# A change to a kernel

A Trainium2 kernel in raw Bass for eight cores. Each change is traced through the code before it is run; then its result is given, and at the end why.

## The inputs

From the reference program:

~~~python
kernel_name = 'mk_macaron_d1_jaxref_4096_70c49c'
~~~

The reference program's inputs, by name, type and shape, before any split over the cores:

~~~text
L0_attn_x: float32 [2, 4096, 4096]
L0_attn_Wq: float32 [4096, 4096]
L0_attn_Wk: float32 [128, 4096]
L0_attn_Wv: float32 [128, 4096]
L0_attn_Wo: float32 [4096, 4096]
L0_ffn_W_base: float32 [4096, 4096]
L0_ffn_b_base: float32 [4096]
L0_ffn_W_router: float32 [8, 4096]
L0_ffn_A: float32 [8, 16, 4096]
L0_ffn_B: float32 [8, 4096, 16]
~~~

## The kernel

This version passes the check below. Parts that the changes do not touch are left out, as marked.

~~~python
import numpy as np
import concourse.bass as bass
import concourse.mybir as mybir
from concourse.bass_utils import run_bass_kernel_spmd
from contextlib import ExitStack
F32 = mybir.dt.float32
BF16 = mybir.dt.bfloat16
AX = mybir.AxisListType
ALU = mybir.AluOpType
ACT = mybir.ActivationFunctionType
D = 4096
NC = 32
H = 32
DH = 128
OWN = 1024
EXT = 1536
NKC = EXT // 128
SCALE = 1.0 / float(np.sqrt(128.0))
EPS = 1e-5
AW = 56784
def resh(ap, shape):
    names = [chr(97 + i) for i in range(len(shape))]
    return ap.rearrange("p (" + " ".join(names) + ") -> p " + " ".join(names),
                        **{n: s for n, s in zip(names, shape)})
class Region:
    def __init__(self, t, off, words):
        self.t, self.off, self.end = t, off, off + words
    def f32(self, words, shape=None):
        o = self.off
        self.off += words
        assert self.off <= self.end, (self.off, self.end)
        ap = self.t[:, o:o + words]
        return resh(ap, shape) if shape else ap
    def bf16(self, n, shape=None):
        ap = self.f32((n + 1) // 2).bitcast(BF16)
        return resh(ap, shape) if shape else ap
    def sub(self, words):
        o = self.off
        self.off += words
        assert self.off <= self.end, (self.off, self.end)
        return Region(self.t, o, words)
    def again(self):
        return Region(self.t, self.off, self.end - self.off)
def program(T):
    nc = bass.Bass("TRN2", target_bir_lowering=False, dynamic_dma_scratch_size=2048)
    dt = lambda n, s, d=F32, k="ExternalInput": nc.dram_tensor(n, s, d, kind=k).ap()
# ... lines 47 to 56 left out
    bb_h = dt("bb", [128, NC])
    cos_h = dt("cosx", [3, 128, 512])
    sin_h = dt("sinx", [3, 128, 512])
    a01_h = dt("a01", [128, 16])
    vm_h = dt("vm", [128, NKC])
# ... lines 62 to 66 left out
    E = ctx.enter_context
    arena = E(nc.sbuf_tensor("arena", [128, AW], F32))
    PS = E(nc.psum_tensor("PS", [128, 4096], F32))
# ... lines 70 to 74 left out
    XCR = [root.sub(8192) for _ in range(3)]
    OR = root.sub(16384)
    WR = [root.sub(2048) for _ in range(3)]
    SGR = root.sub(4096)
    KVR = root.sub(4096)
    xc = [r.again().bf16(NC * 512, (NC, 512)) for r in XCR]
    wring = [r.bf16(NC * 128, (NC, 128)) for r in WR]
    stg_r = SGR.again()
    stg = [stg_r.f32(2048) for _ in range(2)]
    idb = cst.bf16(128)
    onesb = cst.bf16(128)
# ... lines 86 to 110 left out
    o1 = OR.again()
    ring_r = o1.sub(4736)
    ring4 = [ring_r.again().f32(4096)[:, k * 1024:(k + 1) * 1024] for k in range(4)]
    ring4 += [KVR.again().f32(4096)[:, k * 1024:(k + 1) * 1024] for k in range(4)]
    f_ar = ring_r.bf16(NC * 136, (NC, 136))
    xnt = [ring_r.bf16(D)]
    f1 = dict(ar=f_ar, acc1=o1.f32(1536), acc2=o1.f32(1536))
    bbr = o1.sub(2048)
    f1["bb"] = bbr.again().bf16(D)
    csr = [bbr.f32(512) for _ in range(4)]
    hwr = o1.sub(768)
    f1["hw"] = hwr.bf16(EXT)
    tpr = o1.sub(2048)
    xnt.append(tpr.again().bf16(D))
    tabh = [tpr.f32(512) for _ in range(2)]
    f1["tmp"] = [tpr.f32(512) for _ in range(2)]
    xsr = o1.sub(2048)
    f1["xs"] = [xsr.f32(512) for _ in range(4)]
    sqr = o1.sub(1024)
    f1["sqs"] = [sqr.again().f32(1024)[:, k * 512:(k + 1) * 512] for k in range(2)]
    vTb = [sqr.bf16(512) for _ in range(2)]
    OT = OR.again().bf16(2 * H * 512, (2, H, 512))
    x1r = XCR[1].again()
    f2 = dict(ar=x1r.bf16(NC * 136, (NC, 136)), bb=x1r.bf16(D),
              xs=[x1r.f32(512) for _ in range(4)], tmp=[x1r.f32(512) for _ in range(2)],
              hw=x1r.bf16(OWN))
    kv2 = KVR.again()
    f2.update(acc1=kv2.f32(1024), acc2=kv2.f32(1024), sqs=[kv2.f32(512) for _ in range(2)],
              rh=kv2.f32(1024))
    FF = {"f1": f1, "wo": f2, "f2": f2}
    kvr = KVR.again()
    krb = kvr.bf16(EXT)
    vext = kvr.bf16(NKC * 130, (NKC, 130))
    tab = [[kvr.f32(512) for _ in range(2)] for _ in range(2)]
    tab = {0: tab[0], 1: tab[1], 2: tabh}
    att = XCR[2].again()
    sgb = [att.bf16(3072) for _ in range(2)]
    rt1 = [att.f32(512) for _ in range(2)]
    rt2 = [att.f32(512) for _ in range(2)]
    qrb = [att.bf16(512) for _ in range(2)]
    utm = [att.f32(128) for _ in range(4)]
    obf = [att.bf16(128) for _ in range(8)]
    usm = [att.f32(16) for _ in range(2)]
    x2v = XCR[2].again().f32(8192)
    xbuf = [KVR.again().f32(4096), x2v[:, 0:4096], x2v[:, 4096:8192], SGR.again().f32(4096)]
    up0 = XCR[0].again().f32(8192)
    x2s = [up0[:, 4096 + k * 1024:4096 + (k + 1) * 1024] for k in range(4)]
    x2s += [x2v[:, k * 1024:(k + 1) * 1024] for k in range(8)]
    upo = OR.again().f32(8192)
    x2s += [upo[:, k * 1024:(k + 1) * 1024] for k in range(8)]
    xc3 = [xc[0], xc[2]]
    NAMES = ["cst", "setup", "cast", "rcopy", "pcopy", "hwcopy", "acczero",
             "moments", "sqrt", "normed", "turned", "mturn", "dmul", "hwt", "evac", "acc",
             "mlow", "mrcol", "mhwt", "mk", "mout", "mstat",
             "sq", "meanback", "varback", "ln", "rs1", "tables", "kvhalf", "krope", "vmul", "vdone",
             "mkv", "mvt", "c1v", "c1p", "mq", "rope", "qshift", "qmul", "qadd", "msc", "sig", "mav", "comb", "mtr", "ocopy",
             "c2v", "c2p"]
    NAMES += ["stg%d" % k for k in range(2)] + ["xa%d" % k for k in range(4)] + ["xb%d" % k for k in range(4)]
    NAMES += ["xs%d" % k for k in range(4)] + ["st%d" % k for k in range(4)]
    NAMES += ["rg%d" % k for k in range(8)] + ["ry%d" % k for k in range(20)] + ["cs%d" % k for k in range(2)]
    S = {n: E(nc.semaphore("s_" + n)) for n in NAMES}
    C = {n: 0 for n in NAMES}
    def up(name, key, by=1):
        C[name] += by
        T[name, key] = C[name]
        return S[name], by
    def at(name, key):
        return S[name], T.get((name, key), 1)
    TK, TV, TQ, TO, TF = 32, 33, 34, 66, 98
    halves = [(0, 0), (0, 1), (1, 0), (1, 1), ("wa", 0), ("wa", 1), (2, 0), (2, 1), ("bs", 0), ("bs", 1)]
    halves += [(k, hf) for k in range(3, TO + 7) for hf in range(2)] + [("wa2", 0), ("wa2", 1)]
    halves += [(TO + 7, 0), (TO + 7, 1), ("bs2", 0), ("bs2", 1)]
    halves += [(k, hf) for k in range(TO + 8, TF + 32) for hf in range(2)]
    HALF = {key: m for m, key in enumerate(halves)}
    def half_src(key):
        k, hf = key
        cols = slice(hf * 2048, (hf + 1) * 2048)
        if k in ("wa", "wa2"):
            return wa_h[:, cols]
        if k in ("bs", "bs2"):
            return bs_h[:, cols]
        if k < TK:
            return wb_h[k][:, cols]
        if k == TK:
            return wk_h[:, cols]
        if k == TV:
            return wv_h[:, cols]
        if k < TO:
            return wq_h[k - TQ][:, cols]
        if k < TF:
            return wo_h[k - TO][:, cols]
        return wb_h[k - TF][:, cols]
    def half_dst(key):
        k, hf = key
        ch = slice(hf * 16, (hf + 1) * 16)
        if k == "wa":
            return f1["ar"][:, ch, 0:128]
        if k == "wa2":
            return f2["ar"][:, ch, 0:128]
        if k == "bs":
            return resh(f1["bb"], (NC, 128))[:, ch, :]
        if k == "bs2":
            return resh(f2["bb"], (NC, 128))[:, ch, :]
        return wring[k % 3][:, ch, :]
# ... lines 215 to 222 left out
    EV = [("f1",) + p for p in order1] + [("wo",) + p for p in ordero] + [("f2",) + p for p in order2]
    EN = {key: n for n, key in enumerate(EV)}
    MM = [("f1",) + p for p in order1] + [("wo",) + p for p in ordero] + [("f2",) + p for p in prods2]
    MN = {key: n for n, key in enumerate(MM)}
    def bank_of(key):
        base = {"f1": 0, "wo": 96, "f2": 96}[key[0]]
        return (MN[key] - base) % 4
    def before_in_bank(key):
        n = MN[key] - 4
        return MM[n] if n >= 0 and (key[0] != "wo" or n >= 96) else None
    tile_last = {}
    for of in range(32):
        tile_last[of] = ("mk", ("f1", of, 2 if of < 29 else 1))
        tile_last[TO + of] = ("mout", ("wo", of, 1))
        tile_last[TF + of] = ("mk", ("f2", of, 1))
    tile_last[TK] = ("mkv", (1, 0))
    tile_last[TV] = ("mkv", (1, 1))
    for h in range(H):
        tile_last[TQ + h] = ("mq", 2 * h + 1)
    xslot = [0, 1, 2, 0, 1, 2, 0, 1, 2, 0, 3, 0]
    x1_seq = [(t, c) for t in (2, 0, 1) for c in range(0, NC, 2)]
    x1_slot = [n % 8 if n < 32 else n % 4 for n in range(48)]
    x1_after, nx = [], 8
    for n in range(48):
        x1_after.append([])
        while nx < 48 and nx - (8 if nx < 36 else 4) <= n:
            x1_after[n].append(nx)
            nx += 1
    x1_of = {}
    for n, (t, c) in enumerate(x1_seq):
        x1_of[(t, c)] = x1_of[(t, c + 1)] = n
    c1 = lambda n: "c1p" if n % 4 == 3 else "c1v"
    MB = {2: (6, 4), 0: (7, 5), 1: (6, 4)}
    x2_seq = [(t, c) for t in range(2) for c in range(0, NC, 2)]
    x2_slot = [n if n < 12 else 12 + (n - 12) % 8 for n in range(32)]
    x2_after, nx = [], 20
    for n in range(32):
# ... lines 260 to 264 left out
    for n, (t, c) in enumerate(x2_seq):
        x2_of[(t, c)] = x2_of[(t, c + 1)] = n
    c2 = lambda n: "c2p" if n % 4 == 3 else "c2v"
    MB2 = {0: (6, 4), 1: (7, 5)}
    NU = 2 * H
    SC_AT = [19, 21, 23, 25, 27, 29]
    SB = [(2,), (3,), (4,), (5,), (0, 1), (6, 7)]
    AV_AT = {14: 0, 16: 1}
    kv_bank = {2: (0, 1), 0: (2, 3), 1: (4, 5)}
    def ext_slot(e):
        return 8 + e if e < 2 else (e - 2 if e < 10 else e)
    def s_col(j, p):
        if 2 <= j <= 5:
            return (j - 2) * 512 + p * 128
        if j < 2:
            return 2048 + j * 256 + p * 128
        return 2560 + (j - 6) * 256 + (p - 2) * 128
    def sc_bank(u, k):
        return 2 + (6 * u + k) % 3
    def sync(sy):
        sy.dma_start(out=eyef, in_=eye_h).then_inc(*up("cst", 0, 16))
        sy.dma_start(out=bh, in_=bb_h).then_inc(*up("cst", 1, 16))
        sy.dma_start(out=vmf, in_=vm_h).then_inc(*up("cst", 2, 16))
        sy.dma_start(out=a01, in_=a01_h).then_inc(*up("cst", 3, 16))
        sy.dma_start(out=rst, in_=wr_h).then_inc(*up("cst", 4, 16))
        def half(*key):
            m = HALF[key]
            if m >= 2:
                sy.wait_ge(*at("cast", m - 2))
            if m in (10, 11):
                sy.wait_ge(*at("normed", 10))
            sy.dma_start(out=stg[m % 2], in_=half_src(key)).then_inc(*up("stg%d" % (m % 2), m, 16))
        def tile(k):
            half(k, 0)
            half(k, 1)
        def piece(i):
            k = xslot[i]
            if i == 10:
                sy.wait_ge(*at("cast", HALF[("bs", 1)]))
            earlier = [j for j in range(i) if xslot[j] == k]
            if earlier:
                sy.wait_ge(*at("normed", earlier[-1]))
            sy.dma_start(out=xbuf[k][:, 0:2048], in_=xp_h[i][:, 0:2048]).then_inc(*up("xa%d" % k, i, 16))
            sy.dma_start(out=xbuf[k][:, 2048:4096], in_=xp_h[i][:, 2048:4096]).then_inc(*up("xb%d" % k, i, 16))
        def residual(n):
            if n >= len(EV):
                return
            stage, of, t = EV[n]
            k = n % 4
            if stage == "wo" and n - 96 < 4:
                sy.wait_ge(*at("mq", NU - 1))
            elif n >= 4:
                sy.wait_ge(*at("st%d" % k, n - 4))
                before, before_of, _ = EV[n - 4]
                if before != "f2":
                    sy.wait_ge(*at("sq", n - 4))
                    if before_of < 29:
                        sy.wait_ge(*at("acc", ("a1", n - 4)))
            if stage == "f2":
                m = EN["wo", of, t]
                sy.wait_ge(*at("st%d" % (m % 4), m))
            src = {"f1": xr_h, "wo": x1h, "f2": x2h}[stage]
            sy.dma_start(out=FF[stage]["xs"][k], in_=src[t, of]).then_inc(*up("xs%d" % k, n, 16))
        def x1_load(n):
            t, c = x1_seq[n]
            k = x1_slot[n]
            earlier = [j for j in range(n) if x1_slot[j] == k]
            if earlier:
                sy.wait_ge(*at(c1(earlier[-1]), earlier[-1]))
            for of in (c, c + 1):
                m = EN["f1", of, t]
# ... lines 336 to 340 left out
            sy.dma_start(out=resh(ring4[k], (2, 512)), in_=x1h[t, c:c + 2].rearrange("c p n -> p c n")
                         ).then_inc(*up("rg%d" % k, n, 16))
        def x1_loads_behind(first, count):
            for n in range(first, first + count):
                for m in x1_after[n]:
                    x1_load(m)
# ... lines 347 to 362 left out
                residual(i - 5)
        for n in range(7, 10):
            residual(n)
        tile(3)
        for n in range(10, 13):
            residual(n)
        tile(4)
        tile(5)
        n = 13
        for of in range(3, 29):
            if of + 3 < 32:
                tile(of + 3)
            for t in range(3):
                residual(n)
                n += 1
                if of == 25:
                    for m in ((0, 1, 2, 3), (4, 5), (6, 7))[t]:
                        x1_load(m)
        def residual1(n):
            if n < 96:
                residual(n)
        tile(TK)
        residual1(91)
        residual1(92)
        residual1(93)
        x1_loads_behind(0, 2)
        residual1(94)
        x1_loads_behind(2, 5)
        residual1(95)
        x1_loads_behind(7, 5)
        x1_loads_behind(12, 4)
        tile(TV)
        x1_loads_behind(16, 5)
        tile(TQ)
        x1_loads_behind(21, 5)
        tile(TQ + 1)
        x1_loads_behind(26, 3)
        def table(t, j, earlier):
            sy.wait_ge(*at("mk", ("f1", 31, 1)))
            if earlier is not None:
                sy.wait_ge(*at("tables", (earlier, 1)))
            sy.dma_start(out=csr[2 * j], in_=cos_h[t]).then_inc(*up("cs%d" % j, (t, 0), 16))
            sy.dma_start(out=csr[2 * j + 1], in_=sin_h[t]).then_inc(*up("cs%d" % j, (t, 1), 16))
        table(2, 0, None)
        x1_loads_behind(29, 3)
        x1_loads_behind(32, 4)
        x1_loads_behind(36, 3)
        table(0, 1, None)
        x1_loads_behind(39, 4)
        x1_loads_behind(43, 5)
        table(1, 0, 2)
        for u in range(NU - 1):
            half(TQ + 2 + u // 2, u % 2)
        half(TO + 1, 1)
        tile(TO + 2)
        tile(TO + 3)
        for n in range(96, 101):
            residual(n)
        def x2_load(n):
            t, c = x2_seq[n]
            k = x2_slot[n]
            if n >= 20:
                sy.wait_ge(*at(c2(n - 8), n - 8))
            for of in (c, c + 1):
                m = EN["wo", of, t]
                sy.wait_ge(*at("st%d" % (m % 4), m))
            if n < 12:
                sy.wait_ge(*at("mtr", NU - 1))
                sy.wait_ge(*at("ocopy", NU - 1))
                sy.wait_ge(*at("comb", (NU - 1, 3)))
                sy.wait_ge(*at("qadd", NU - 1))
                sy.wait_ge(*at("mq", NU - 1))
            else:
                sy.wait_ge(*at("mout", ("wo", 31, 0)))
            sy.dma_start(out=resh(x2s[k], (2, 512)), in_=x2h[t, c:c + 2].rearrange("c p n -> p c n")
                         ).then_inc(*up("ry%d" % k, n, 16))
        def x2_loads_behind(first, count):
            for n in range(first, first + count):
                for m in x2_after[n]:
                    x2_load(m)
        def residualo(n):
            if n < 160:
                residual(n)
        n = 101
        for of in range(1, 29):
            if of > 1 and of not in (4, 5):
                tile(TO + of + 3)
            if of == 4:
# ... lines 451 to 504 left out
    def gpsimd(q):
# ... lines 506 to 508 left out
        def store(stage, of, t, sums=True):
            n = EN[stage, of, t]
            f = FF[stage]
            xs = f["xs"][n % 4]
            dst = {"f1": x1h, "wo": x2h, "f2": out_h}[stage]
            q.wait_ge(*at("evac", n))
            q.dma_start(out=dst[t, of], in_=xs).then_inc(*up("st%d" % (n % 4), n, 16))
            if sums:
                a1 = f["acc1"][:, tk(t)]
                a2 = f["acc2"][:, tk(t)]
                if (stage, t) in last_sum:
                    q.wait_ge(*at("acc", ("a2", last_sum[stage, t])))
                q.tensor_tensor(a1, a1, xs, ALU.add).then_inc(*up("acc", ("a1", n)))
                q.wait_ge(*at("sq", n))
                q.tensor_tensor(a2, a2, f["sqs"][n % 2], ALU.add).then_inc(*up("acc", ("a2", n)))
                last_sum[stage, t] = n
        for t in range(3):
            for of in range(3):
                store("f1", of, t)
        for of in range(3, 29):
            for t in range(3):
                store("f1", of, t)
        def center1(first, count):
            for n in range(first, first + count):
                if n % 4 == 3:
                    t, c = x1_seq[n]
                    q.wait_ge(*at("rg%d" % x1_slot[n], n))
                    q.wait_ge(*at("meanback", ("f1", t)))
                    q.wait_ge(*at("mk", ("f1", 31, t)))
                    q.tensor_tensor(xc[t][:, c:c + 2, :], resh(ring4[x1_slot[n]], (2, 512)),
                                    f1["acc1"][:, tk(t)].unsqueeze(1).broadcast_to([128, 2, 512]),
                                    ALU.subtract).then_inc(*up("c1p", n))
        store("f1", 29, 2, False)
        store("f1", 30, 2, False)
        store("f1", 31, 2, False)
        center1(0, 2)
        store("f1", 29, 0, False)
        center1(2, 5)
        store("f1", 30, 0, False)
        center1(7, 5)
        store("f1", 31, 0, False)
        center1(12, 4)
        store("f1", 29, 1, False)
        center1(16, 5)
        store("f1", 30, 1, False)
        center1(21, 5)
        store("f1", 31, 1, False)
        center1(26, 22)
        for u in range(NU):
            q.wait_ge(*at("qshift", u))
            if u == 0:
                q.wait_ge(*at("tables", (1, 1)))
            q.tensor_tensor(rt2[u % 2], rt2[u % 2], tab[u % 2][1], ALU.mult).then_inc(*up("qmul", u))
            q.wait_ge(*at("qmul", u))
            q.wait_ge(*at("rope", u))
            if u >= 2:
                q.wait_ge(*at("sig", (u - 2, 5)))
            q.tensor_tensor(qrb[u % 2], rt1[u % 2], rt2[u % 2], ALU.add).then_inc(*up("qadd", u))
        q.wait_ge(*at("acczero", "wo"))
        q.drain()
        store("wo", 0, 0)
        store("wo", 0, 1)
        for of in range(1, 29):
            for t in range(2):
                store("wo", of, t)
        def center2(first, count):
            for n in range(first, first + count):
                if n % 4 == 3:
                    t, c = x2_seq[n]
                    q.wait_ge(*at("ry%d" % x2_slot[n], n))
                    q.wait_ge(*at("meanback", ("wo", t)))
                    if n >= 8:
# ... lines 581 to 587 left out
                                    ALU.subtract).then_inc(*up("c2p", n))
        store("wo", 29, 0, False)
        store("wo", 30, 0, False)
        store("wo", 31, 0, False)
        center2(0, 3)
        store("wo", 29, 1, False)
        center2(3, 5)
        store("wo", 30, 1, False)
        center2(8, 5)
        store("wo", 31, 1, False)
        center2(13, 19)
        for of, t in order2:
            store("f2", of, t, False)
        for n in range(220, 224):
            q.wait_ge(*at("st%d" % (n % 4), n))
    def scalar(a):
        def cast(*key, parts=1, behind=None):
            m = HALF[key]
            k, hf = key
            if behind is not None:
                a.wait_ge(*behind)
            a.wait_ge(*at("stg%d" % (m % 2), m))
            if not isinstance(k, str) and k >= 3 and hf == 0:
                a.wait_ge(*at(*tile_last[k - 3]))
            src, dst = resh(stg[m % 2], (16, 128)), half_dst(key)
            n = 16 // parts
            for j in range(parts - 1):
                a.activation(dst[:, j * n:(j + 1) * n, :], src[:, j * n:(j + 1) * n, :], ACT.Copy)
            a.activation(dst[:, 16 - n:16, :], src[:, 16 - n:16, :], ACT.Copy).then_inc(*up("cast", m))
        def tile(k, parts=1):
            cast(k, 0, parts=parts)
            cast(k, 1, parts=parts)
        def deviation(i):
            a.wait_ge(*at("moments", i))
            a.activation(std[i % 2], meanvar[i % 2][:, 1:2], ACT.Sqrt, bias=eps4, scale=4.0).then_inc(*up("sqrt", i))
        def turned(i):
            t, p = i // 4, i % 4
            for g in range(4):
                a.wait_ge(*at("mturn", (i, g)))
                a.activation(xc[t][:, 8 * g:8 * g + 8, p * 128:(p + 1) * 128],
                             resh(bankh(6 + g % 2)[:, 0:1024], (8, 128)), ACT.Copy).then_inc(*up("turned", (i, g)))
        def gate(stage, t):
            if stage == "f2":
                a.wait_ge(*at("mrcol", t))
                if t > 0:
                    a.wait_ge(*at("hwt", (stage, t - 1)))
                a.activation(rcol, bank(6)[:, 0:4], ACT.Copy).then_inc(*up("rcopy", t))
            a.wait_ge(*at("dmul", (stage, t)))
            a.activation(p1, dm, ACT.Sigmoid, scale=2.0)
            a.activation(p2, dm, ACT.Sigmoid, scale=-2.0).then_inc(*up("pcopy", (stage, t)))
        def hwcopy(stage, t):
            a.wait_ge(*at("mhwt", (stage, t)))
            a.activation(FF[stage]["hw"][:, tk(t)], bankh(4)[:, 0:512], ACT.Copy).then_inc(*up("hwcopy", (stage, t)))
        def sq(stage, of, t):
            n = EN[stage, of, t]
            f = FF[stage]
            a.wait_ge(*at("evac", n))
            if stage == "wo" and n - 96 < 2:
                a.wait_ge(*at("acczero", "wo"))
            elif n >= 2:
                a.wait_ge(*at("acc", ("a2", n - 2)))
            a.activation(f["sqs"][n % 2], f["xs"][n % 4], ACT.Square).then_inc(*up("sq", n))
        def late(stage, of, t):
            n = EN[stage, of, t]
            f = FF[stage]
            s = f["sqs"][n % 2].bitcast(BF16)
            a.wait_ge(*at("evac", n))
            ps, po, pt = EV[n - 2]
            if po < 29:
                a.wait_ge(*at("acc", ("a2", n - 2)))
            else:
                a.wait_ge(*at("mstat", (ps, pt, po - 29)))
            a.activation(s[:, 0:512], f["xs"][n % 4], ACT.Copy)
            a.activation(s[:, 512:1024], f["xs"][n % 4], ACT.Square).then_inc(*up("sq", n))
        def stat(stage, t, mb):
            f = FF[stage]
            a.wait_ge(*at("mstat", (stage, t, 2)))
            a.activation(f["acc1"][:, tk(t)], bank(mb), ACT.Copy)
            a.activation(f["acc2"][:, tk(t)], bank(mb), ACT.Square).then_inc(*up("meanback", (stage, t)))
        for i in range(3):
            deviation(i)
            turned(i)
        cast(0, 0)
        deviation(3)
        turned(3)
        cast(0, 1)
        tile(1)
        a.wait_ge(*at("cst", 4))
        a.activation(f1["ar"][:, :, 128:136], resh(rst, (NC, 8)), ACT.Copy)
        cast("wa", 0)
        cast("wa", 1)
        tile(2)
        gate("f1", 0)
        hwcopy("f1", 0)
        for i in range(4, 8):
            deviation(i)
            turned(i)
        cast("bs", 0)
        cast("bs", 1)
        for of in range(3):
            sq("f1", of, 0)
        deviation(8)
        gate("f1", 1)
        hwcopy("f1", 1)
        for of in range(3):
            deviation(9 + of)
            turned(8 + of)
            sq("f1", of, 1)
        turned(11)
        tile(3)
        gate("f1", 2)
        hwcopy("f1", 2)
        for of in range(3):
            sq("f1", of, 2)
        tile(4)
        for of in range(3, 29):
            tile(of + 2)
            for t in range(3):
                sq("f1", of, t)
        tile(31)
        late("f1", 29, 2)
        late("f1", 30, 2)
        late("f1", 31, 2)
        stat("f1", 2, 6)
        late("f1", 29, 0)
        late("f1", 30, 0)
        late("f1", 31, 0)
        stat("f1", 0, 7)
        late("f1", 29, 1)
        tile(TK)
        late("f1", 30, 1)
        tile(TV)
        late("f1", 31, 1)
        tile(TQ)
        def rs1(t):
            a2 = f1["acc2"][:, tk(t)]
            a.wait_ge(*at("varback", ("f1", t)))
            a.activation(a2, a2, ACT.Ln, bias=eps1, scale=1.0).then_inc(*up("ln", ("f1", t)))
            a.wait_ge(*at("ln", ("f1", t)))
            a.activation(a2, a2, ACT.Exp, scale=-0.5).then_inc(*up("rs1", t))
        stat("f1", 1, 6)
        rs1(2)
        rs1(0)
        tile(TQ + 1)
        rs1(1)
        def ocopy(u):
            a.wait_ge(*at("mtr", u))
            if u == 0:
                a.wait_ge(*at("vdone", 1))
                for of, t in ((31, 0), (31, 2), (31, 1), (30, 1), (29, 1)):
                    n = EN["f1", of, t]
                    a.wait_ge(*at("st%d" % (n % 4), n))
                a.wait_ge(*at("c1p", 47))
            a.activation(OT[:, u % 2, u // 2, :], bankh(7)[:, 0:512], ACT.Copy).then_inc(*up("ocopy", u))
        def sigmoid(u, k):
            a.wait_ge(*at("msc", (u, k)))
            if u >= 2:
                a.wait_ge(*at("mav", (u - 2, 3)))
            a.activation(sgb[u % 2][:, k * 512:(k + 1) * 512], bank(sc_bank(u, k)), ACT.Sigmoid,
                         scale=SCALE).then_inc(*up("sig", (u, k)))
        def qshift(u):
            a.wait_ge(*at("rope", u))
            if u >= 2:
                a.wait_ge(*at("qadd", u - 2))
            a.activation(rt2[u % 2][0:64], bank(u % 2)[64:128], ACT.Copy)
            a.activation(rt2[u % 2][64:128], bank(u % 2)[0:64], ACT.Copy).then_inc(*up("qshift", u))
        for u in range(NU):
            qshift(u)
            if u < NU - 1:
                cast(TQ + 2 + u // 2, u % 2, parts=2)
            else:
                cast(TO + 1, 1, parts=2)
            if u >= 2:
                ocopy(u - 2)
# ... lines 762 to 767 left out
        for of in range(1, 29):
# ... lines 769 to 773 left out
            for t in range(2):
# ... lines 775 to 778 left out
                if of in (4, 5) and t == 0:
                    name = "wa2" if of == 4 else "bs2"
                    cast(name, 0)
                    cast(name, 1)
        tile(TO + 31)
        late("wo", 29, 0)
# ... lines 785 to 793 left out
        def rs2(t):
            rh = f2["rh"][:, tk(t)]
            a.wait_ge(*at("varback", ("wo", t)))
            a.activation(rh, f2["acc2"][:, tk(t)], ACT.Ln, bias=eps4, scale=4.0).then_inc(*up("ln", ("wo", t)))
            a.wait_ge(*at("ln", ("wo", t)))
            a.activation(rh, rh, ACT.Exp, scale=-0.5).then_inc(*up("rs1", ("wo", t)))
        stat("wo", 1, 7)
        rs2(0)
# ... lines 802 to 813 left out
    def vector(v):
# ... lines 815 to 822 left out
        v.drain()
        v.tensor_scalar(bh, bh, 0.5, None, ALU.mult)
        v.memset(f1["acc1"], 0.0)
        v.memset(f1["acc2"], 0.0).then_inc(*up("acczero", "f1"))
        def normalise(i):
            j, k = i % 2, xslot[i]
            x = xbuf[k]
            for g in range(8):
                if g == 0:
                    v.wait_ge(*at("xa%d" % k, i))
                if g == 4:
                    v.wait_ge(*at("xb%d" % k, i))
                v.bn_stats(stats[j][:, g, :], x[:, g * 512:(g + 1) * 512])
            v.drain()
# ... lines 837 to 842 left out
            v.tensor_scalar(xnt[j], x, meanvar[j][:, 0:1], rstd[j], ALU.subtract,
                            ALU.mult).then_inc(*up("normed", i))
        arv = resh(PS[:, 4 * 512:6 * 512], (4, 256))
        b8 = lambda x: x.unsqueeze(2).broadcast_to([128, 4, 8])
        def gating(stage, t):
# ... lines 848 to 853 left out
            v.drain()
            v.scalar_tensor_tensor(msk, eq1, -1e30, ltm, ALU.mult, ALU.add)
            v.drain()
            v.reduce_max(m2, msk, axis=AX.X)
            v.drain()
            v.tensor_tensor(eq2, msk, b8(m2), ALU.is_equal)
            if stage == "f1":
                v.tensor_tensor(dm, m1, m2, ALU.subtract).then_inc(*up("dmul", (stage, t)))
            else:
                v.tensor_tensor(dm, m1, m2, ALU.subtract)
                v.drain()
                v.wait_ge(*at("rcopy", t))
                v.tensor_tensor(dm, dm, rcol, ALU.mult).then_inc(*up("dmul", (stage, t)))
            v.wait_ge(*at("pcopy", (stage, t)))
            v.scalar_tensor_tensor(eq1, eq1, 2.0, b8(p1), ALU.mult, ALU.mult)
            v.scalar_tensor_tensor(eq2, eq2, 2.0, b8(p2), ALU.mult, ALU.mult)
            v.drain()
            v.tensor_tensor(eq1, eq1, eq2, ALU.add)
            v.drain()
            h4 = resh(hwt, (4, 8, 16))
            if (stage, t) != ("f1", 0):
                v.wait_ge(*at("mhwt", (stage, t - 1) if t > 0 else ("f1", 2)))
            for p in range(3):
                v.tensor_tensor(h4[:, p], resh(arv[:, p, 0:128], (8, 16)),
                                eq1[:, p, :].unsqueeze(2).broadcast_to([128, 8, 16]), ALU.mult)
            v.tensor_tensor(h4[:, 3], resh(arv[:, 3, 0:128], (8, 16)),
                            eq1[:, 3, :].unsqueeze(2).broadcast_to([128, 8, 16]),
                            ALU.mult).then_inc(*up("hwt", (stage, t)))
        def evac(stage, of, t):
            key = (stage, of, t)
            n = EN[key]
            f = FF[stage]
            xs = f["xs"][n % 4]
            b = bank(bank_of(key))
            v.wait_ge(*at("mout", key))
            v.wait_ge(*at("xs%d" % (n % 4), n))
            if stage == "wo":
                v.tensor_tensor(xs, b, xs, ALU.add).then_inc(*up("evac", n))
            elif stage == "f1":
                v.scalar_tensor_tensor(xs, b, bh[:, of:of + 1], xs, ALU.add, ALU.add).then_inc(*up("evac", n))
            else:
                if of == 0:
                    v.wait_ge(*at("rs1", ("wo", t)))
                v.tensor_tensor(b, b, f["rh"][:, tk(t)], ALU.mult)
                v.drain()
                v.scalar_tensor_tensor(xs, b, bh[:, of:of + 1], xs, ALU.add, ALU.add).then_inc(*up("evac", n))
        def varback(stage, t, sb):
            a2 = FF[stage]["acc2"][:, tk(t)]
            v.wait_ge(*at("meanback", (stage, t)))
            v.tensor_tensor(a2, bank(sb), a2, ALU.subtract).then_inc(*up("varback", (stage, t)))
        for i in range(4):
            normalise(i)
# ... lines 906 to 918 left out
        for of in range(3, 29):
            for t in range(3):
                evac("f1", of, t)
        def center1(first, count):
            for n in range(first, first + count):
                if n % 4 != 3:
                    t, c = x1_seq[n]
                    v.wait_ge(*at("rg%d" % x1_slot[n], n))
                    if n % 16 == 0:
                        v.wait_ge(*at("meanback", ("f1", t)))
                        v.wait_ge(*at("mk", ("f1", 31, t)))
                    v.tensor_tensor(xc[t][:, c:c + 2, :], resh(ring4[x1_slot[n]], (2, 512)),
                                    bank(MB[t][0]).unsqueeze(1).broadcast_to([128, 2, 512]),
                                    ALU.subtract).then_inc(*up("c1v", n))
        evac("f1", 29, 2)
        evac("f1", 30, 2)
        evac("f1", 31, 2)
        varback("f1", 2, 4)
        center1(0, 2)
        evac("f1", 29, 0)
        center1(2, 5)
        evac("f1", 30, 0)
        center1(7, 5)
        evac("f1", 31, 0)
        center1(12, 4)
        varback("f1", 0, 5)
        evac("f1", 29, 1)
        center1(16, 5)
        evac("f1", 30, 1)
        center1(21, 5)
        evac("f1", 31, 1)
        def tables(t, j):
            a2 = f1["acc2"][:, tk(t)]
            v.wait_ge(*at("cs%d" % j, (t, 1)))
            v.wait_ge(*at("rs1", t))
            v.tensor_tensor(tab[t][0], csr[2 * j], a2, ALU.mult)
            v.tensor_tensor(tab[t][1], csr[2 * j + 1], a2, ALU.mult).then_inc(*up("tables", (t, 1)))
            v.drain()
        def rotate(src, tb, r1, r2):
            v.tensor_tensor(r1, src, tb[0], ALU.mult)
            v.tensor_tensor(r2[0:64], src[64:128], tb[1][0:64], ALU.mult)
            return v.tensor_tensor(r2[64:128], src[0:64], tb[1][64:128], ALU.mult)
        def keys(t):
            v.wait_ge(*at("mkv", (t, 0)))
            if t == 2:
                v.wait_ge(*at("c1v", 30))
                v.wait_ge(*at("c1p", 31))
            rotate(bank(kv_bank[t][0]), tab[t], f1["tmp"][0], f1["tmp"][1]).then_inc(*up("kvhalf", (t, 0)))
            v.drain()
            v.tensor_tensor(krb[:, tk(t)], f1["tmp"][0], f1["tmp"][1], ALU.add).then_inc(*up("krope", t))
        def values(t):
            j = t % 2
            v.wait_ge(*at("mkv", (t, 1)))
            if t == 2:
                v.wait_ge(*at("mstat", ("f1", 1, 2)))
            if t == 0:
                v.wait_ge(*at("mvt", 2))
            v.tensor_tensor(vTb[j], bank(kv_bank[t][1]), f1["acc2"][:, tk(t)],
                            ALU.mult).then_inc(*up("vmul", t))
        def values_back(t):
            sl = slice(t * 4, t * 4 + 4)
            v.wait_ge(*at("mvt", t))
            v.tensor_tensor(vext[:, sl, 0:128], resh(bankh(7)[:, 0:512], (4, 128)),
                            vmb[:, sl].unsqueeze(2).broadcast_to([128, 4, 128]), ALU.mult)
            v.tensor_copy(vext[:, sl, 128:129], vmb[:, sl].unsqueeze(2)).then_inc(*up("vdone", t))
        center1(26, 3)
        varback("f1", 1, 4)
        tables(2, 0)
        center1(29, 3)
        keys(2)
        center1(32, 4)
        values(2)
        center1(36, 3)
        tables(0, 1)
        values_back(2)
        keys(0)
        center1(39, 4)
        values(0)
        center1(43, 5)
        v.memset(vext[:, :, 129:130], 0.0)
        values_back(0)
        tables(1, 0)
        keys(1)
        values(1)
        values_back(1)
        def rope(u):
            j = u % 2
            v.wait_ge(*at("mq", u))
            if u >= 2:
                v.wait_ge(*at("qadd", u - 2))
            v.tensor_tensor(rt1[j], bank(j), tab[j][0], ALU.mult).then_inc(*up("rope", u))
        def combine(u, p):
            sm = usm[p // 2]
            s0 = bank(5)[:, 128:129]
            win = bass.AP(s0.tensor, s0.offset, [s0.ap[0], (512, 2), (130, 2), (130, 2)])
            Q = (u % 2) * 4 + p
            v.wait_ge(*at("mav", (u, p + 1)))
            v.reduce_sum(resh(sm[:, 0:4], (2, 2)), win, axis=AX.X)
            v.drain()
            v.reciprocal(sm[:, 4:8], sm[:, 0:4])
            v.drain()
            v.tensor_tensor(sm[:, 8:12], sm[:, 4:8], a01[:, 2 * Q:2 * Q + 4], ALU.mult)
            v.drain()
            v.tensor_tensor(sm[:, 12:14], resh(sm[:, 8:12], (2, 2))[:, :, 0], resh(sm[:, 8:12], (2, 2))[:, :, 1],
                            ALU.add)
            for i in range(2):
                v.tensor_scalar(utm[2 * i], bank(5 + i)[:, 0:128], sm[:, 8 + 2 * i:9 + 2 * i], None, ALU.mult)
            v.drain()
            for i in range(2):
                v.scalar_tensor_tensor(utm[2 * i + 1], bank(5 + i)[:, 130:258], sm[:, 12 + i:13 + i], utm[2 * i],
                                       ALU.mult, ALU.add)
            v.drain()
            if u >= 2 and p == 0:
                v.wait_ge(*at("mtr", u - 2))
            for i in range(2):
                v.scalar_tensor_tensor(obf[(u % 2) * 4 + p + i], bank(5 + i)[:, 260:388],
                                       sm[:, 9 + 2 * i:10 + 2 * i], utm[2 * i + 1],
                                       ALU.mult, ALU.add).then_inc(*up("comb", (u, p + i)))
        for u in range(NU + 2):
            if u < NU:
# ... lines 1039 to 1048 left out
        def center2(first, count):
            for n in range(first, first + count):
                if n % 4 != 3:
                    t, c = x2_seq[n]
                    v.wait_ge(*at("ry%d" % x2_slot[n], n))
                    if n % 16 == 0:
                        v.wait_ge(*at("meanback", ("wo", t)))
# ... lines 1056 to 1083 left out
    def tensor(t_):
        pe = t_
        def weights(k, c):
            if c == 0:
                pe.wait_ge(*at("cast", HALF[(k, 0)]))
            if c == 16:
                pe.wait_ge(*at("cast", HALF[(k, 1)]))
        def turn(i):
            x = xnt[i % 2]
# ... lines 1093 to 1105 left out
        def lowrank(stage, xct, t, p):
# ... lines 1107 to 1110 left out
            if stage == "f1":
                pe.wait_ge(*at("turned", (4 * t + p, 3)))
                if t == 0 and p == 0:
                    pe.wait_ge(*at("cast", HALF[("wa", 1)]))
                if t > 0 and p == 0:
                    pe.wait_ge(*at("hwcopy", ("f1", t - 1)))
                if t > 0 and p == 2:
                    pe.wait_ge(*at("hwt", ("f1", t - 1)))
            else:
                if t == 0 and p == 0:
                    pe.wait_ge(*at("cast", HALF[("bs2", 1)]))
                    pe.wait_ge(*at("varback", ("wo", 0)))
                if t == 0 and p == 2:
# ... lines 1124 to 1129 left out
        def rcolumn(t):
            rh = f2["rh"][:, tk(t)]
            pe.wait_ge(*at("rs1", ("wo", t)))
            if t == 1:
                pe.wait_ge(*at("rcopy", 0))
            for p in range(3):
                pe.matmul(bank(6)[:, p:p + 1], rh[0:1, p * 128:(p + 1) * 128], one1[0:1, 0:1], start=True, stop=True)
            pe.matmul(bank(6)[:, 3:4], rh[0:1, 384:512], one1[0:1, 0:1], start=True,
                      stop=True).then_inc(*up("mrcol", t))
        def gtrans(stage, t):
            pe.wait_ge(*at("hwt", (stage, t)))
            for p in range(3):
                pe.transpose(bankh(4)[:, p * 128:(p + 1) * 128], hwt[:, p * 128:(p + 1) * 128], idb)
            pe.transpose(bankh(4)[:, 384:512], hwt[:, 384:512], idb).then_inc(*up("mhwt", (stage, t)))
        def products(key, xct, k, between=None, stop=False, last=True):
            w = wring[k % 3]
            b = bank(bank_of(key))
# ... lines 1147 to 1149 left out
            for c in range(NC):
                weights(k, c)
                mm = pe.matmul(b, w[:, c, :], xct[:, c, :], start=(c == 0), stop=(stop and c == NC - 1))
                if c == NC - 1:
                    mm.then_inc(*up("mout" if stop else "mk", key))
                if between is not None:
                    between(c)
        def bias(key):
            stage, of, t = key
            f = FF[stage]
            if of < 3:
                pe.wait_ge(*at("hwcopy", (stage, t)))
            pe.matmul(bank(bank_of(key)), f["bb"][:, of * 128:(of + 1) * 128], f["hw"][:, tk(t)], start=False,
                      stop=True).then_inc(*up("mout", key))
        def stat(stage, t, n, mb, sb):
            f = FF[stage]
            if n == 0:
                last = EN[stage, 28, t]
                pe.wait_ge(*at("acc", ("a2", last)))
                pe.matmul(bank(mb), onesf, f["acc1"][:, tk(t)], start=True, stop=False)
                pe.matmul(bank(sb), onesf, f["acc2"][:, tk(t)], start=True, stop=False)
            m = EN[stage, 29 + n, t]
            s = f["sqs"][m % 2].bitcast(BF16)
            pe.wait_ge(*at("sq", m))
            pe.matmul(bank(mb), onesb, s[:, 0:512], start=False, stop=(n == 2))
            pe.matmul(bank(sb), onesb, s[:, 512:1024], start=False,
                      stop=(n == 2)).then_inc(*up("mstat", (stage, t, n)))
        def lowranks(t):
            for p in range(4):
                lowrank("f1", xc[t], t, p)
# ... lines 1180 to 1189 left out
        lowranks(1)
        pe.wait_ge(*at("cast", HALF[("bs", 1)]))
        for of in range(3):
            bias(("f1", of, 0))
# ... lines 1194 to 1213 left out
        def stat1(t, n):
            def between(c):
                if c == 18:
                    if n == 0 and t == 2:
                        pe.wait_ge(*at("turned", (11, 3)))
                        pe.wait_ge(*at("hwcopy", ("f1", 2)))
                        pe.wait_ge(*at("hwt", ("f1", 2)))
                    stat("f1", t, n, *MB[t])
            return between
        def stat11(c):
            if c == 18:
                pe.wait_ge(*at("c1v", 14))
                pe.wait_ge(*at("varback", ("f1", 2)))
                stat("f1", 1, 0, *MB[1])
        def group1(of, t, between=None):
            products(("f1", of, t), xc[t], of, between)
            bias(("f1", of, t))
# ... lines 1231 to 1238 left out
        group1(31, 1, stat11)
        def keyval(t, which, between=None):
            k = (TK, TV)[which]
            w = wring[k % 3]
# ... lines 1243 to 1263 left out
        def vtrans(t):
            pe.wait_ge(*at("vmul", t))
            if t == 2:
                pe.wait_ge(*at("c1v", 30))
                pe.wait_ge(*at("c1p", 31))
            if t == 0:
                pe.wait_ge(*at("vdone", 2))
            if t == 1:
                pe.wait_ge(*at("vdone", 0))
            for p in range(3):
                pe.transpose(bankh(7)[:, p * 128:(p + 1) * 128], vTb[t % 2][:, p * 128:(p + 1) * 128], idb)
            pe.transpose(bankh(7)[:, 384:512], vTb[t % 2][:, 384:512], idb).then_inc(*up("mvt", t))
        def stat12(c):
            if c == 10:
                stat("f1", 1, 1, *MB[1])
            if c == 18:
                stat("f1", 1, 2, *MB[1])
# ... lines 1281 to 1284 left out
        vtrans(2)
        def queries(u, between=None):
            h, hf = u // 2, u % 2
            w = wring[(TQ + h) % 3]
# ... lines 1289 to 1291 left out
            else:
                pe.wait_ge(*at(*(("kvhalf", (2, 0)) if u == 0 else ("vmul", 2))))
            for c in range(NC):
                if h == 0 and c % 2 == 0:
# ... lines 1296 to 1303 left out
        def score(u, k):
# ... lines 1305 to 1311 left out
            else:
                pe.wait_ge(*at("sig", (u, k - 3) if k >= 3 else (u - 1, k + 3)))
            for i, j in enumerate(js):
                s = ext_slot(4 * (u % 2) + j)
# ... lines 1316 to 1334 left out
        def otrans(u):
            pe.wait_ge(*at("comb", (u, 3)))
            if u > 0:
                pe.wait_ge(*at("ocopy", u - 1))
            for p in range(3):
                pe.transpose(bankh(7)[:, p * 128:(p + 1) * 128], obf[(u % 2) * 4 + p], idb)
            pe.transpose(bankh(7)[:, 384:512], obf[(u % 2) * 4 + 3], idb).then_inc(*up("mtr", u))
        def attend(u):
            def between(c):
                if u >= 1 and c in AV_AT:
                    weigh(u - 1, AV_AT[c])
                if u >= 2 and c == 17:
                    otrans(u - 2)
                if u < NU and c in SC_AT:
                    score(u, SC_AT.index(c))
                if u >= 1 and c == 31:
                    weigh(u - 1, 2)
                    weigh(u - 1, 3)
            return between
# ... lines 1354 to 1360 left out
        def first(t, u, between):
            pe.wait_ge(*at("ocopy", u - 3))
            pe.wait_ge(*at("rope", u - 2 if t == 1 else u - 1))
            pe.wait_ge(*at("qshift", u - 2 if t == 1 else u - 1))
            w = wring[TO % 3]
            for c in range(NC):
                if c < 31:
                    weights(TO, c)
                    pe.matmul(bank(t), w[:, c, :], OT[:, t, c, :], start=(c == 0), stop=False)
                between(c)
        def last_head(t):
            pe.wait_ge(*at("ocopy", NU - 2 + t))
            pe.matmul(bank(t), wring[TO % 3][:, 31, :], OT[:, t, 31, :], start=False,
                      stop=True).then_inc(*up("mout", ("wo", 0, t)))
# ... lines 1375 to 1378 left out
        def stat2(t, n):
            def between(c):
                if c == 18:
                    if n == 0 and t == 0:
                        pe.wait_ge(*at("sig", (NU - 1, 5)))
                        pe.wait_ge(*at("comb", (NU - 1, 3)))
                    stat("wo", t, n, *MB2[t])
            return between
# ... lines 1387 to 1398 left out
        products(("wo", 31, 1), OT[:, 1], TO + 31, stat2(1, 1), stop=True)
        def centred(t, between=None):
            def run(c):
                if between is not None:
                    between(c)
                if c % 2 == 1 and c < 31:
                    n = x2_of[(t, c + 1)]
                    pe.wait_ge(*at(c2(n), n))
            pe.wait_ge(*at(c2(16 * t), 16 * t))
            return run
        def group2(of, t, between=None):
            products(("f2", of, t), xc3[t], TF + of, between)
        group2(0, 0, centred(0, stat2(1, 2)))
# ... lines 1412 to 1442 left out
def build():
    T = {}
    program(T)[1].close()
    known = dict(T)
    made = program(T)
    assert known == T
    return made
def _rope_tables(pos):
    inv = 1.0 / (10000.0 ** (np.arange(0, DH, 2, dtype=np.float32) / np.float32(DH)))
    f = np.outer(pos.astype(np.float32), inv)
    cos = np.zeros((len(pos), DH), dtype=np.float32)
    sin = np.zeros((len(pos), DH), dtype=np.float32)
    cos[:, 0::2] = np.cos(f); cos[:, 1::2] = np.cos(f)
    sin[:, 0::2] = np.sin(f); sin[:, 1::2] = np.sin(f)
    return cos, sin
def _tiles(w):
    o, i = w.shape
    return np.ascontiguousarray(
        w.reshape(o // 128, 128, i // 128, 128).transpose(0, 3, 2, 1)).reshape(o // 128, 128, i)
def kernel(L0_attn_x, L0_attn_Wq, L0_attn_Wk, L0_attn_Wv, L0_attn_Wo,
           L0_ffn_W_base, L0_ffn_b_base, L0_ffn_W_router, L0_ffn_A, L0_ffn_B):
    x = np.asarray(L0_attn_x, np.float32)
    B, S, _ = x.shape
# ... lines 1466 to 1525 left out
~~~

## The check

Each version is built for the chip and then run in the instruction-level simulator with its race detector on. The run must end, and the outputs must be finite and agree with the reference within bounds. A version can fail by a data race, a semaphore race, a deadlock, NaN or inf, wrong values, a read of memory that it has not written, or a refusal by the build. The simulator fills memory that was never written with NaN and refuses most reads of bytes that still belong to an earlier tile.

## Change 1, to the kernel above

~~~diff
--- before.py
+++ after.py
@@ -129,6 +129,7 @@
     sqr = o1.sub(1024)
     f1["sqs"] = [sqr.again().f32(1024)[:, k * 512:(k + 1) * 512] for k in range(2)]
     vTb = [sqr.bf16(512) for _ in range(2)]
+    cs_of = {2: tabh, 0: (csr[0], csr[1]), 1: (csr[2], csr[3])}
     OT = OR.again().bf16(2 * H * 512, (2, H, 512))
     x1r = XCR[1].again()
     f2 = dict(ar=x1r.bf16(NC * 136, (NC, 136)), bb=x1r.bf16(D),
@@ -167,7 +168,7 @@
              "c2v", "c2p"]
     NAMES += ["stg%d" % k for k in range(2)] + ["xa%d" % k for k in range(4)] + ["xb%d" % k for k in range(4)]
     NAMES += ["xs%d" % k for k in range(4)] + ["st%d" % k for k in range(4)]
-    NAMES += ["rg%d" % k for k in range(8)] + ["ry%d" % k for k in range(20)] + ["cs%d" % k for k in range(2)]
+    NAMES += ["rg%d" % k for k in range(8)] + ["ry%d" % k for k in range(20)] + ["cs%d" % k for k in range(3)]
     S = {n: E(nc.semaphore("s_" + n)) for n in NAMES}
     C = {n: 0 for n in NAMES}
     def up(name, key, by=1):
@@ -381,7 +382,9 @@
         def residual1(n):
             if n < 96:
                 residual(n)
-        tile(TK)
+        def table(t):
+            sy.dma_start(out=cs_of[t][0], in_=cos_h[t]).then_inc(*up("cs%d" % t, 0, 16))
+            sy.dma_start(out=cs_of[t][1], in_=sin_h[t]).then_inc(*up("cs%d" % t, 1, 16))
         residual1(91)
         residual1(92)
         residual1(93)
@@ -389,28 +392,14 @@
         residual1(94)
         x1_loads_behind(2, 5)
         residual1(95)
-        x1_loads_behind(7, 5)
-        x1_loads_behind(12, 4)
-        tile(TV)
-        x1_loads_behind(16, 5)
-        tile(TQ)
-        x1_loads_behind(21, 5)
-        tile(TQ + 1)
-        x1_loads_behind(26, 3)
-        def table(t, j, earlier):
-            sy.wait_ge(*at("mk", ("f1", 31, 1)))
-            if earlier is not None:
-                sy.wait_ge(*at("tables", (earlier, 1)))
-            sy.dma_start(out=csr[2 * j], in_=cos_h[t]).then_inc(*up("cs%d" % j, (t, 0), 16))
-            sy.dma_start(out=csr[2 * j + 1], in_=sin_h[t]).then_inc(*up("cs%d" % j, (t, 1), 16))
-        table(2, 0, None)
-        x1_loads_behind(29, 3)
-        x1_loads_behind(32, 4)
-        x1_loads_behind(36, 3)
-        table(0, 1, None)
-        x1_loads_behind(39, 4)
-        x1_loads_behind(43, 5)
-        table(1, 0, 2)
+        x1_loads_behind(7, 13)
+        table(2)
+        x1_loads_behind(20, 3)
+        sy.wait_ge(*at("mk", ("f1", 31, 1)))
+        table(0)
+        x1_loads_behind(23, 6)
+        table(1)
+        x1_loads_behind(29, 19)
         for u in range(NU - 1):
             half(TQ + 2 + u // 2, u % 2)
         half(TO + 1, 1)
@@ -549,11 +538,11 @@
         store("f1", 31, 0, False)
         center1(12, 4)
         store("f1", 29, 1, False)
-        center1(16, 5)
+        center1(16, 4)
         store("f1", 30, 1, False)
-        center1(21, 5)
+        center1(20, 3)
         store("f1", 31, 1, False)
-        center1(26, 22)
+        center1(23, 25)
         for u in range(NU):
             q.wait_ge(*at("qshift", u))
             if u == 0:
@@ -704,8 +693,14 @@
             tile(of + 2)
             for t in range(3):
                 sq("f1", of, t)
+        def fetch(*key):
+            m = HALF[key]
+            a.wait_ge(*at("cast", m - 2))
+            a.dma_start(out=stg[m % 2], in_=half_src(key)).then_inc(*up("stg%d" % (m % 2), m, 16))
         tile(31)
+        fetch(TK, 0)
         late("f1", 29, 2)
+        fetch(TK, 1)
         late("f1", 30, 2)
         late("f1", 31, 2)
         stat("f1", 2, 6)
@@ -714,11 +709,16 @@
         late("f1", 31, 0)
         stat("f1", 0, 7)
         late("f1", 29, 1)
-        tile(TK)
+        cast(TK, 0)
+        cast(TK, 1)
+        fetch(TV, 0)
+        fetch(TV, 1)
         late("f1", 30, 1)
-        tile(TV)
+        cast(TV, 0)
         late("f1", 31, 1)
-        tile(TQ)
+        fetch(TQ, 0)
+        cast(TV, 1)
+        fetch(TQ, 1)
         def rs1(t):
             a2 = f1["acc2"][:, tk(t)]
             a.wait_ge(*at("varback", ("f1", t)))
@@ -728,8 +728,12 @@
         stat("f1", 1, 6)
         rs1(2)
         rs1(0)
+        rs1(1)
+        cast(TQ, 0)
+        cast(TQ, 1)
+        fetch(TQ + 1, 0)
+        fetch(TQ + 1, 1)
         tile(TQ + 1)
-        rs1(1)
         def ocopy(u):
             a.wait_ge(*at("mtr", u))
             if u == 0:
@@ -943,16 +947,16 @@
         center1(12, 4)
         varback("f1", 0, 5)
         evac("f1", 29, 1)
-        center1(16, 5)
+        center1(16, 4)
         evac("f1", 30, 1)
-        center1(21, 5)
+        center1(20, 3)
         evac("f1", 31, 1)
-        def tables(t, j):
+        def tables(t):
             a2 = f1["acc2"][:, tk(t)]
-            v.wait_ge(*at("cs%d" % j, (t, 1)))
+            v.wait_ge(*at("cs%d" % t, 1))
             v.wait_ge(*at("rs1", t))
-            v.tensor_tensor(tab[t][0], csr[2 * j], a2, ALU.mult)
-            v.tensor_tensor(tab[t][1], csr[2 * j + 1], a2, ALU.mult).then_inc(*up("tables", (t, 1)))
+            v.tensor_tensor(tab[t][0], cs_of[t][0], a2, ALU.mult)
+            v.tensor_tensor(tab[t][1], cs_of[t][1], a2, ALU.mult).then_inc(*up("tables", (t, 1)))
             v.drain()
         def rotate(src, tb, r1, r2):
             v.tensor_tensor(r1, src, tb[0], ALU.mult)
@@ -981,23 +985,21 @@
             v.tensor_tensor(vext[:, sl, 0:128], resh(bankh(7)[:, 0:512], (4, 128)),
                             vmb[:, sl].unsqueeze(2).broadcast_to([128, 4, 128]), ALU.mult)
             v.tensor_copy(vext[:, sl, 128:129], vmb[:, sl].unsqueeze(2)).then_inc(*up("vdone", t))
-        center1(26, 3)
+        center1(23, 6)
         varback("f1", 1, 4)
-        tables(2, 0)
         center1(29, 3)
+        tables(2)
         keys(2)
+        values(2)
         center1(32, 4)
-        values(2)
-        center1(36, 3)
-        tables(0, 1)
+        tables(0)
+        keys(0)
+        center1(36, 12)
+        v.memset(vext[:, :, 129:130], 0.0)
         values_back(2)
-        keys(0)
-        center1(39, 4)
         values(0)
-        center1(43, 5)
-        v.memset(vext[:, :, 129:130], 0.0)
         values_back(0)
-        tables(1, 0)
+        tables(1)
         keys(1)
         values(1)
         values_back(1)
~~~

### Trace

1. The hunks, in diff order.
 - New `cs_of`: t=2 maps to `tabh`, t=0 to `csr[0], csr[1]`, t=1 to `csr[2], csr[3]`.
 - Semaphores `cs0..cs1` become `cs0..cs2`.
 - Sync: `tile(TK)`, `tile(TV)`, `tile(TQ)` and `tile(TQ + 1)` go. `table(t)` loses its per-call waits, one `mk` wait for `("f1", 31, 1)` stays before `table(0)`, and the x1 loads are regrouped.
 - GpSimd: center1 groups 16+5, 21+5, 26+22 become 16+4, 20+3, 23+25.
 - Scalar: new `fetch`, which issues DMAs into `stg[m % 2]` and increments `stg0`/`stg1` for TK, TV, TQ and TQ+1. The casts are split and `rs1(1)` moves earlier.
 - Vector: center1 is regrouped, `tables(t)` takes a new source and semaphore, and keys/values are reordered.

2. Table buffers. `tabh` is the first 1024 words of `tpr`, shared with `xnt[1]`, and `tab[2]` is `tabh`. `tables(2)` therefore multiplies in place, `tab[2][0] = cs_of[2][0] * a2`, with identical input and output patterns, so no partial overlap arises. Is `xnt[1]` still being read when `table(2)` lands? It is issued after `x1_loads_behind(7, 13)`, whose loads wait on c1(7) to c1(19). c1(16) to c1(19) follow `meanback ("f1", 0)`, far behind the turns and gating of all twelve pieces. Nothing printed has `xnt[1]` in use there, so this closes.

3. The `csr` words overlap `f1["bb"]`. `bias(("f1", 31, 1))` runs after the `mk` increment and reads bf16 columns 3968:4096, which are words 1984:2048, inside `csr[3]`. `table(0)` writes words 0:1024 behind `mk (f1,31,1)`; earlier biases precede that product on the PE, and the Trainium skill's TensorE page states that matmuls complete in program order. `table(1)` writes words 1024:2048 with no `mout` wait of its own. Is that bias read ordered before it? `x1_loads_behind(23, 6)` issues loads 31 to 35. Load 32 is in slot 0, whose previous user is 24, so it waits for `c1v` 24. On Vector, `center1(23, 6)` comes after `evac("f1", 31, 1)`, which waits for `mout` of (31,1). The chain bias, evac wait, `c1v` 24, load 32, `table(1)` holds.

4. x1 regrouping. `x1_after[n]` is n+8 for n up to 27, empty for 28 to 31, and n+4 for 32 to 43. The sync wait on `mk (f1,31,1)` sits after loads 28 to 30 and before load 31. Does that product need load 31 or later? `stat11` waits for `c1v` 14 and `varback ("f1", 2)`, both earlier. `center1(20, 3)` needs loads 20 to 22, issued behind c1(12) to c1(14). No cycle shows in the printed lines; 336-340 are left out.

5. The staging buffers themselves. `fetch(TK, 0)` waits `at("cast", m - 2)`, the cast of (31,0), which `tile(31)` has just issued on Scalar. The completion wait protects `stg[0]` from being overwritten while read. Later, sync's `half(TQ + 2, 0)` waits for the cast of (TQ+1,0). The buffer hand-over is sound if the stg waits carry the right values.

6. Do they? The target values come from `up`: `C[name] += by` and `T[name, key] = C[name]`. `C` counts in the order Python traces the code, not in run order. Previously sync alone incremented `stg0`/`stg1`, so trace order equalled run order. Now two engine bodies share each counter, and each body is traced as one function. `build` runs `program` twice, but that only makes forward references known; the counts repeat, and `assert known == T` is satisfied.

7. Numbers for `stg0`. `halves` holds 10 + 140 + 2 + 4 + 112 = 268 entries, 134 per parity. Four tiles of two halves move to Scalar, four per parity, leaving sync 130 per parity. `HALF[(32, 0)]` = 10 + 2*29 = 68, so (TK,0) uses `stg0`, and 34 halves (m = 0, 2, ..., 66) come before it.

8. With `sync` traced before `scalar`, as they are defined, sync takes values 16 to 2080 for its 130 halves, and `fetch(TK, 0)` then records 131*16 = 2096. In the run, 34 sync halves bring `stg0` to 544 and the fetch brings it to 560. `cast(TK, 0)` executes `a.wait_ge(*at("stg%d" % (m % 2), m))`, a wait for 2096.

9. Can other increments carry it to 2096? Sync's next half after tile 31 is (TQ+2,0), m = 10 + 2*33 = 76, and it waits for cast 74, which is (TQ+1,0). That cast stands on Scalar behind the blocked `cast(TK, 0)`. `fetch(TV, 0)` and the later fetches also stand behind it on the same queue. `stg0` stays at 560. PE `keyval` needs the TK weights and `stat12` follows, so `meanback ("f1", 1)` and c1(32) onward stall too.

10. The lines calling the engine bodies are left out, so the reverse trace order needs testing. With Scalar first, its four fetches on `stg0` take 16 to 64 and sync's m=0 takes 80. `cast(0, 0)` waits for 80, while sync can issue only m=0 and then m=2 waits for cast 0, leaving `stg0` at 16. That order hangs as well, so the result does not rest on the hidden call order.

11. Remaining places. `cs0..cs2` are incremented by sync only, two DMAs each, and the wait is for 32, the full total. `rs1(1)` placed before the TQ casts waits for `varback ("f1", 1)`, which Vector issues after `center1(23, 6)`; those loads do not need the TQ casts. In `tables(1)` the target is `tab[1]`, a region apart from its source. `up("cs%d" % t, 0, 16)` and its partner keep distinct keys. No second fault shows in these lines.

12. Weighing: the shared trace-time count on `stg0`/`stg1` gives `cast(TK, 0)` a target that only later halves could reach, and those wait on that same Scalar queue. It occurs on every schedule. The forecast is that the run stops in the first-stage tail with Scalar waiting on `stg0`, a deadlock.

Verdict before the run: it deadlocks (chance of passing: 3 in 100).

### Result

The version deadlocked.

~~~text
DeadlockException: Deadlock detected!
simulate(): machine quiescent with 5 timeline(s) still parked — deadlock:
  Core 0: DVE waits for ACT, ACT waits for SP, SP waits for DVE.
  Core 0: DVE is stuck at I-6907 (EventSemaphore, just before kernel.py:907): s_meanback (Sem123) is 2 and must be >= 3. ACT I-3953 (Activation, kernel.py:655) would add 1, but comes 28 instructions after I-3925, where ACT is stuck; 2 more instructions would add to it.
  Core 0: ACT is stuck at I-3925 (EventSemaphore, just before kernel.py:605): s_stg0 (Sem149) is 560 and must be >= 2096. SP I-803 (DMACopy, kernel.py:297) would add 16, but comes 49 instructions after I-754, where SP is stuck; 98 more instructions would add to it.
  Core 0: SP is stuck at I-754 (EventSemaphore, just before kernel.py:342): s_c1v (Sem134) is 22 and must be >= 25. DVE I-6910 (TensorTensor, kernel.py:934) would add 1, but comes 3 instructions after I-6907, where DVE is stuck; 13 more instructions would add to it.
  Core 0: PE is stuck at I-14280 (EventSemaphore, just before kernel.py:1261): s_cast (Sem102) is 68 and must be >= 69. ACT I-3927 (Activation, kernel.py:605) would add 1, but comes 2 instructions after I-3925, where ACT is stuck; 199 more instructions would add to it.
  Core 0: PL is stuck at I-2390 (EventSemaphore, just before kernel.py:527): s_meanback (Sem123) is 2 and must be >= 3. ACT I-3953 (Activation, kernel.py:655) would add 1, but comes 28 instructions after I-3925, where ACT is stuck; 2 more instructions would add to it.
~~~

## Trying a fix

Steps 6 to 9 found this fault: `s_stg0` stands at 560 while ACT needs 2096 for `cast(TK, 0)`, because `fetch` and `half` share one trace-time count. The repair gives the fetches their own semaphores, which `cast` awaits for those four tiles.

~~~diff
--- before.py
+++ after.py
@@ -170,4 +170,5 @@
     NAMES += ["xs%d" % k for k in range(4)] + ["st%d" % k for k in range(4)]
     NAMES += ["rg%d" % k for k in range(8)] + ["ry%d" % k for k in range(20)] + ["cs%d" % k for k in range(3)]
+    NAMES += ["ft%d" % k for k in range(2)]
     S = {n: E(nc.semaphore("s_" + n)) for n in NAMES}
     C = {n: 0 for n in NAMES}
@@ -596,5 +597,6 @@
             if behind is not None:
                 a.wait_ge(*behind)
-            a.wait_ge(*at("stg%d" % (m % 2), m))
+            ring = "ft%d" if k in (TK, TV, TQ, TQ + 1) else "stg%d"
+            a.wait_ge(*at(ring % (m % 2), m))
             if not isinstance(k, str) and k >= 3 and hf == 0:
                 a.wait_ge(*at(*tile_last[k - 3]))
@@ -697,5 +699,5 @@
             m = HALF[key]
             a.wait_ge(*at("cast", m - 2))
-            a.dma_start(out=stg[m % 2], in_=half_src(key)).then_inc(*up("stg%d" % (m % 2), m, 16))
+            a.dma_start(out=stg[m % 2], in_=half_src(key)).then_inc(*up("ft%d" % (m % 2), m, 16))
         tile(31)
         fetch(TK, 0)
~~~

`ft0` and `ft1` each count 16 to 64 in Scalar order, and `stg0` and `stg1` count only sync halves, so every target is reachable. Each refill still waits for the cast two halves earlier, which keeps the buffers and counts ordered. Two semaphores more fit. The remaining risk is the reordered keys, values and centring against left-out PE waits, which the first deadlock may have hidden; the printed dependences close. Chance of passing: 85 in 100.

The patched version passed the check.

The run confirms the cause: with `ft0` and `ft1` for the fetches the check passes, and the left-out PE waits that the forecast doubted let it end; it was not run on a chip. The patch cures the fault. No engine gains a wait, and the fetches stay on Scalar, so no part of the change is given up. The cost is two semaphores. In the printed lines each other semaphore is incremented from one engine body, and the passing run shows no further place that needs mending.

## Why change 1 failed

The rule that decides it is in `up`: `C[name] += by`, stored as the value to await, so targets follow the order in which the Python bodies are traced. A semaphore incremented from two bodies gets right targets only if the run order matches. Before change 1 sync alone incremented `stg0`, so the two orders agreed.

A chip would be harmed (not run): the Trainium skill's overview says engines synchronize only through semaphores, so the unreachable wait would hang it.

The trace in hindsight. The forecast was right, and by the real cause. Steps 6 to 9 decided it, and the message bears out their numbers.

Step 9's "c1(32) onward stall" holds. The message adds that Vector stops earlier. Vector parks in `varback("f1", 1, 4)` after `center1(23, 6)`, so its stall starts at c1(29). `c1v` is 22, which is 29 positions less the 7 that Pool takes.

Step 10's open doubt, the hidden call order, is settled: the awaited value means sync was traced before Scalar. Its reverse case was not run.

Step 9's link from `keyval` to `stat12` rests partly on left-out lines. The message shows PE waiting for `s_cast` 69 with 68 present, consistent with it.

Step 11 names no second fault, and the patched version passes with those lines unchanged.

To carry over. When an instruction that increments a counted semaphore moves to another engine's body, check whether wait targets are accumulated in trace order, and compare each target with the count that the run can have reached by that wait.
